# A change to a kernel

A Trainium2 kernel in raw Bass. Each change is traced through the code before it is run; then its result is given, and at the end why.

## The inputs

The reference program's inputs, by name, type and shape:

~~~text
L0_attn_x: float32 [1, 2048, 128]
L0_attn_W_disp: float32 [128, 256]
L0_attn_W_val: float32 [128, 128]
L0_attn_rel_pos_emb: float32 [64, 16]
L0_attn_W_strain: float32 [16, 16]
L0_attn_W_pos: float32 [16, 16]
L0_attn_W_bond: float32 [16, 1]
L0_attn_W_dmg: float32 [16, 16]
L0_attn_b_dmg: float32 [16]
L0_attn_W_dmg_out: float32 [16, 1]
L0_attn_b_dmg_out: float32 [1]
L0_attn_W_cproj: float32 [128, 128]
L0_ffn_m1: float32 [128, 64]
L0_ffn_m2: float32 [64, 8, 64]
L0_ffn_mb: float32 [8, 64]
L0_ffn_w1: float32 [128, 8, 64]
L0_ffn_w2: float32 [64, 8, 128]
L0_ffn_b2: float32 [128]
L1_attn_in_proj_w: float32 [512, 128]
L1_attn_out_proj_w: float32 [128, 256]
L1_attn_conv_w_f: float32 [256, 4]
L1_attn_conv_b_f: float32 [256]
L1_attn_x_proj_w_f: float32 [40, 256]
L1_attn_dt_proj_w_f: float32 [256, 8]
L1_attn_dt_proj_b_f: float32 [256]
L1_attn_A_log_f: float32 [256, 16]
L1_attn_D_f: float32 [256]
L1_attn_conv_w_r: float32 [256, 4]
L1_attn_conv_b_r: float32 [256]
L1_attn_x_proj_w_r: float32 [40, 256]
L1_attn_dt_proj_w_r: float32 [256, 8]
L1_attn_dt_proj_b_r: float32 [256]
L1_attn_A_log_r: float32 [256, 16]
L1_attn_D_r: float32 [256]
L1_ffn_Wg: float32 [128, 128]
L1_ffn_bg: float32 [128]
L1_ffn_We: float32 [8, 128, 128]
L1_ffn_be: float32 [8, 128]
L2_attn_in_proj_w: float32 [384, 128]
L2_attn_in_proj_b: float32 [384]
L2_attn_out_proj_w: float32 [128, 128]
L2_attn_out_proj_b: float32 [128]
L2_attn_Qp_w: float32 [64, 128]
L2_attn_Qp_b: float32 [64]
L2_attn_Kp_w: float32 [64, 128]
L2_attn_Kp_b: float32 [64]
L2_attn_Vp_w: float32 [128, 128]
L2_attn_Vp_b: float32 [128]
L2_attn_lam: float32 []
L2_attn_ff1_w: float32 [512, 128]
L2_attn_ff1_b: float32 [512]
L2_attn_ff2_w: float32 [128, 512]
L2_attn_ff2_b: float32 [128]
L2_attn_ln1_g: float32 [128]
L2_attn_ln1_b: float32 [128]
L2_attn_ln2_g: float32 [128]
L2_attn_ln2_b: float32 [128]
L2_ffn_w1_w: float32 [512, 128]
L2_ffn_w1_s: float32 [512]
L2_ffn_w2_w: float32 [512, 128]
L2_ffn_w2_s: float32 [512]
L2_ffn_h1_w: float32 [512, 512]
L2_ffn_h1_s: float32 [512]
L2_ffn_h2_w: float32 [512, 512]
L2_ffn_h2_s: float32 [512]
L2_ffn_w3_w: float32 [128, 512]
L2_ffn_w3_s: float32 [128]
L3_attn_w_qkv: float32 [384, 128]
L3_attn_w_o: float32 [128, 128]
L3_ffn_w_gate: int32 [384, 128]
L3_ffn_w_up: int32 [384, 128]
L3_ffn_w_down: int32 [128, 384]
~~~

## The kernel

This version passes the check below. Parts that the changes do not touch are left out, as marked.

~~~python
from contextlib import ExitStack
import concourse.bass as bass
from concourse import mybir
P = 128
T = 2048
TB = T // P
C = 128
CH = 512
NCH = T // CH
F32 = mybir.dt.float32
BF16 = mybir.dt.bfloat16
I32 = mybir.dt.int32
# ... lines 13 to 18 left out
        self.eng, self.sem, self.n, self.base = eng, sem, 0, 0
# ... lines 20 to 23 left out
    def enter(self, i, per, first=0):
# ... lines 25 to 29 left out
class Room:
    def __init__(self, nc, ctx, tag):
        self.nc, self.ctx, self.tag = nc, ctx, tag
    def sb(self, name, shape, dt=F32):
        return self.ctx.enter_context(self.nc.sbuf_tensor(f"{self.tag}_{name}", shape, dt))
    def sem(self, name):
        return self.ctx.enter_context(self.nc.semaphore(f"{self.tag}_{name}"))
# ... lines 37 to 42 left out
    g.ident = r.sb("ident", [P, P])
    g.ones = r.sb("ones", [P, P])
    g.eps = r.sb("eps", [P, 1])
    g.ps = ctx.enter_context(nc.psum_tensor("ps", [P, 8 * CH], F32))
# ... lines 47 to 62 left out
def layernorm_transpose(nc, g, tag, load=None, src=None, affine=None, natural=None, transposed=True):
    src = g.X if src is None else src
    with ExitStack() as ctx:
# ... lines 66 to 73 left out
        steps, var_ready, std_ready = r.sem("steps"), r.sem("var_ready"), r.sem("std_ready")
# ... lines 75 to 78 left out
        with nc.Block() as block:
# ... lines 80 to 85 left out
            def _(dve):
# ... lines 87 to 103 left out
                for b in range(0, TB, 2):
                    ins = dve.tensor_scalar(xn[:, b, :], src[:, b, :], mv[:, b, 0:1], rs[:, b:b + 1], ALU.subtract, ALU.mult)
# ... lines 106 to 132 left out
def bond_attention(nc, g, I):
    NH, HS, BD, W = 16, 8, 16, 64
# ... lines 135 to 142 left out
    ND, NP_, NBT = 5, 3, 4
    D_AT = (3, 4, 5, 6, 7)
    RING = (4, 5, 6)
    VB = 7
    with ExitStack() as ctx:
        r = Room(nc, ctx, "l0a")
        A = r.sb("A", [P, 2, 2, PAD + T])
# ... lines 150 to 152 left out
        wv = r.sb("wv", [C, C])
# ... lines 154 to 162 left out
        with ExitStack() as ctx2:
# ... lines 164 to 171 left out
            wo = r2.sb("wo", [P, 2])
# ... lines 173 to 254 left out
        dd = r.sb("diff_dve", [P, ND, 4, CH])
# ... lines 256 to 258 left out
        E = r.sb("exps", [P, 4, W, HH])
# ... lines 260 to 262 left out
        O = r.sb("o", [P, 4, C])
        OT = r.sb("oT", [C, CH])
# ... lines 265 to 270 left out
        maxd, expd = r.sem("max_done"), r.sem("exp_done")
# ... lines 272 to 281 left out
        def slot(s):
# ... lines 283 to 289 left out
        def window(s):
            p, q, hf, dg, k, n = place(s)
            first = A[:, hf, k, q * CH + 16 * dg + n + 1:q * CH + 16 * dg + n + 2]
            return bass.AP(first.tensor, first.offset, [list(first.ap[0]), [4, 4], [1, CH]])
        with nc.Block() as block:
# ... lines 295 to 391 left out
            def _(dve):
# ... lines 393 to 396 left out
                def values_copy(q, shifted):
                    u = use("v", q, shifted)
                    dve.wait_ge(filled, u + 1)
                    src = bank(RING[u % len(RING)]).rearrange("p (b h e) -> p b h e", b=4, e=HS)
# ... lines 401 to 491 left out
                for s in range(NT):
# ... lines 493 to 503 left out
                    src = window(s)
                    if k == 0:
                        dve.tensor_tensor(out, src, bank(0).unsqueeze(1).broadcast_to([P, 4, CH]), ALU.subtract).then_inc(diff_dve, 1)
                    else:
                        for c in range(4):
                            d = 16 * dg + 4 * c + n
                            ins = dve.scalar_tensor_tensor(out[:, c, :], src[:, c, :], pos[:, d:d + 1], bank(1), ALU.add, ALU.subtract)
# ... lines 511 to 569 left out
def masked_ffn(nc, g, I):
# ... lines 571 to 573 left out
    with ExitStack() as ctx:
# ... lines 575 to 597 left out
        lr_ps, lr_sb, const, steps = r.sem("lr_in_psum"), r.sem("lr_copied"), r.sem("const_ready"), r.sem("steps")
        lgt, up, hot, tied, act_ready = r.sem("logits_in_psum"), r.sem("mid_in_psum"), r.sem("equal_found"), r.sem("priority_ready"), r.sem("mid_masked")
        tr, mt, yps, xad, eqd = r.sem("mid_transposed"), r.sem("midT_copied"), r.sem("y_in_psum"), r.sem("x_added"), r.sem("logits_read")
        xb = r.sem("x_biased")
        with nc.Block() as block:
# ... lines 603 to 614 left out
            def _(pe):
# ... lines 616 to 628 left out
                def back(b):
# ... lines 630 to 664 left out
            def _(dve):
# ... lines 666 to 668 left out
                def mask(b):
# ... lines 670 to 674 left out
                    ins = dve.tensor_tensor(grp(eq[:, b % 2, :]), lg, mx[:, b % 2, :].unsqueeze(2).broadcast_to([P, D1, D2]), ALU.is_equal)
# ... lines 676 to 688 left out
                def finish(b):
                    dve.wait_ge(yps, b + 1)
                    dve.tensor_tensor(g.X[:, b, :], g.X[:, b, :], g.ps[:, (6 + b % 2) * CH:(6 + b % 2) * CH + C], ALU.add).then_inc(xad, 1)
# ... lines 692 to 700 left out
def mamba(nc, g, I):
    DI, NS, KW, R = 256, 16, 4, 8
    HV = DI // P
# ... lines 704 to 706 left out
    with ExitStack() as ctx:
# ... lines 708 to 741 left out
        with ExitStack() as ctx1:
# ... lines 743 to 749 left out
            ed, ud, ld_, steps, asteps, dtd = r1.sem("exp_done"), r1.sem("u_done"), r1.sem("ln_done"), r1.sem("steps"), r1.sem("act_steps"), r1.sem("dt_done")
            aready, stored = r1.sem("a_exp"), r1.sem("bc_stored")
            with nc.Block() as block:
# ... lines 753 to 815 left out
                def _(dve):
# ... lines 817 to 821 left out
                    for n in range(2 * HV):
# ... lines 823 to 826 left out
                        for k in range(1, KW):
                            ins = dve.scalar_tensor_tensor(xc[:, i, h, :], xi[:, h, at[k]:at[k] + T], cw[:, i, h, k:k + 1], xc[:, i, h, :],
# ... lines 829 to 852 left out
        with ExitStack() as ctx2:
# ... lines 854 to 870 left out
            with nc.Block() as block:
# ... lines 872 to 912 left out
                def _(dve):
                    step = Steps(dve, s1)
                    def scan(m):
                        gr, i, half, n, h = place(m)
                        view = slice(None, None, -1) if i else slice(None)
                        first = 0.0 if gr % 2 == 0 else state[:, i, n * HV + h:n * HV + h + 1]
# ... lines 919 to 954 left out
        with ExitStack() as ctx3:
            r3 = Room(nc, ctx3, "l1o")
            sz = r3.sb("sz", [P, HV, T])
            zps, szd, gd, yps, xad = r3.sem("z_in_psum"), r3.sem("silu_done"), r3.sem("gated"), r3.sem("y_in_psum"), r3.sem("x_added")
# ... lines 959 to 990 left out
def gated_experts(nc, g, I):
    E = 8
    with ExitStack() as ctx:
# ... lines 994 to 997 left out
        be = r.sb("be", [E, C])
# ... lines 999 to 1017 left out
        const, steps, lps, sub, expd, hot = r.sem("const_ready"), r.sem("steps"), r.sem("logits_in_psum"), r.sem("max_subtracted"), r.sem("exp_done"), r.sem("expert_known")
        otr, ocp, zps, zrd, bps, bcp = r.sem("onehot_transposed"), r.sem("onehot_copied"), r.sem("z_in_psum"), r.sem("z_read"), r.sem("bias_in_psum"), r.sem("bias_copied")
        xad, yd, probd, psteps = r.sem("x_added"), r.sem("chosen_done"), r.sem("prob_ready"), r.sem("pool_steps")
        with nc.Block() as block:
            @block.gpsimd
            def _(pool):
# ... lines 1024 to 1026 left out
                for b in range(TB):
# ... lines 1028 to 1031 left out
                    pool.tensor_tensor(g.X[:, b, :], g.X[:, b, :], acc[:, b % 2, :], ALU.add).then_inc(xad, 1)
            @block.tensor
            def _(pe):
# ... lines 1035 to 1041 left out
                mm.then_inc(otr, 1)
# ... lines 1043 to 1054 left out
            def _(act):
                act.wait_ge(sub, 1)
                act.activation(ex[:, :, :], lg[:, :, :], ACT.Exp).then_inc(expd, 1)
                act.wait_ge(otr, 1)
                act.copy(ohT[:, :, :].rearrange("e b t -> e (b t)"), g.ps[0:E, T:2 * T]).then_inc(ocp, 1)
                for b in range(TB):
                    act.wait_ge(bps, b + 1)
                    if b >= 2:
                        act.wait_ge(xad, b - 1)
                    act.copy(acc[:, b % 2, :], g.ps[:, (4 + b % 2) * CH:(4 + b % 2) * CH + C]).then_inc(bcp, 1)
            @block.vector
            def _(dve):
                step = Steps(dve, steps)
                for q in range(NCH):
                    dve.wait_ge(lps, q + 1)
                    last = dve.tensor_tensor(lg[:, 4 * q:4 * q + 4, :], g.ps[:, q * CH:(q + 1) * CH].rearrange("p (b c) -> p b c", c=C),
                                             bg[:, :].unsqueeze(1).broadcast_to([P, 4, C]), ALU.add)
                step(last)
                bc = lambda v: v.unsqueeze(2).broadcast_to([P, TB, C])
# ... lines 1074 to 1077 left out
                step(dve.tensor_tensor(eq[:, :, :], eq[:, :, :], pri[:, :].unsqueeze(1).broadcast_to([P, TB, C]), ALU.mult))
# ... lines 1079 to 1081 left out
                dve.wait_ge(expd, 1)
                step(dve.tensor_reduce(pr[:, :], ex[:, :, :], AX, ALU.add))
                step(dve.reciprocal(pr[:, :], pr[:, :]))
                dve.sem_inc(probd, 1)
                for b in range(TB):
                    o = (b % 2) * 2 * CH
                    dve.wait_ge(zps, b + 1)
                    dve.tensor_tensor(z[:, b % 2, :, :], g.ps[:, o:o + 2 * CH].rearrange("p (e f) -> p e f", e=E),
                                      oh[:, b, :].unsqueeze(2).broadcast_to([P, E, C]), ALU.mult).then_inc(zrd, 1)
                    dve.wait_ge(zrd, b + 1)
# ... lines 1092 to 1098 stand in the diff
    KR = PR + 3
    G4 = NH // 4
    QC = 1024
    with ExitStack() as ctx:
        r = Room(nc, ctx, tag)
        Qs = r.sb("Qs", [KR, 2, 4, T], BF16)
        Ks = r.sb("Ks", [KR, 2, 4, T], BF16)
        stacked = [r.sem("stacked0"), r.sem("stacked1")]
# ... lines 1107 to 1112 stand in the diff
        over = rg.sb("over", [1, 1], I32)
        mp = rg.sb("guard_parts", [NH, 3, T], BF16)
        mparts = nc.dram_tensor(f"{tag}_mparts", [3, NH, T], BF16, kind="Internal").ap()
        def split_guard(dve, step, split):
            for p_ in range(3):
                step(dve.tensor_copy(mp[:, p_, :], mT[:, :]))
                if p_ < 2:
                    step(dve.tensor_tensor(mT[:, :], mT[:, :], mp[:, p_, :], ALU.subtract))
            dve.sem_inc(split, 1)
# ... lines 1122 to 1126 left out
        def stack(sp, i, hg, slot, sem):
            heads = slice(hg * 4 * HS, (hg + 1) * 4 * HS)
            for a in range(3):
                for b in range(3):
                    rows = slice((3 * a + b) * HS, (3 * a + b + 1) * HS)
                    dst, part = ((Qs, a), (Ks, b))[i]
                    sp.dma_start(dst[rows, slot, :, :], parts[i, part, heads, :].rearrange("(h e) t -> e h t", e=HS)).then_inc(sem, 16)
        def stack_guard(sp, hg, slot, sem):
            sp.dma_start(Qs[PR:KR, slot, :, :], mparts[:, hg * 4:hg * 4 + 4, :]).then_inc(sem, 16)
        with ExitStack() as ctx1:
            r1 = Room(nc, ctx1, tag + "p")
# ... lines 1138 to 1144 stand in the diff
            qps, qcp, steps, split, stored = r1.sem("qk_in_psum"), r1.sem("qk_copied"), r1.sem("steps"), r1.sem("split"), [r1.sem("parts_stored0"), r1.sem("parts_stored1")]
            vps, vcp, onesd, ones_in = r1.sem("v_in_psum"), r1.sem("v_copied"), r1.sem("ones_ready"), r1.sem("ones_stacked")
            squared, selr, nps, kmd, und, ups = r1.sem("squared"), r1.sem("head_rows"), r1.sem("norms_in_psum"), r1.sem("kmax_done"), r1.sem("guard_done"), r1.sem("guards_in_row")
            gsplit, gstored = r1.sem("guard_split"), r1.sem("guard_stored")
            with nc.Block() as block:
                @block.gpsimd
                def _(pool):
                    pool.memset(sel[:, :], 1.0).then_inc(selr, 1)
                    pool.wait_ge(selr, 1)
                    pool.affine_select(out=sel[:, :], in_=sel[:, :], compare_op=ALU.is_ge, fill=0.0, base=0, pattern=[[-HS, NH]],
                                       channel_multiplier=1).then_inc(selr, 1)
                    pool.wait_ge(selr, 2)
                    pool.affine_select(out=sel[:, :], in_=sel[:, :], compare_op=ALU.is_ge, fill=0.0, base=HS - 1, pattern=[[HS, NH]],
                                       channel_multiplier=-1).then_inc(selr, 1)
                @block.tensor
                def _(pe):
                    for i in range(2):
                        for q in range(NCH):
                            mm = pe.matmul(g.ps[:, i * T + q * CH:i * T + (q + 1) * CH], wqkv[:, i, :], g.hT[:, q * CH:(q + 1) * CH],
# ... lines 1164 to 1166 left out
                    for i in (1, 2):
# ... lines 1168 to 1170 left out
                        for q in range(NCH):
                            mm = pe.matmul(g.ps[0:NH, T + q * CH:T + (q + 1) * CH], sel[:, :], sq[:, q * CH:(q + 1) * CH], start=True, stop=True)
# ... lines 1173 to 1177 left out
                    pe.matmul(g.ps[0:1, T:T + NH], kmax[:, 1:2], g.ident[0:NH, 0:NH], start=True, stop=True).then_inc(ups, 1)
                @block.scalar
                def _(act):
                    for i, s in enumerate((q_scale, k_scale)):
                        act.wait_ge(qps, i + 1)
                        b = 0.0 if bias is None else bias[i]
                        act.activation(f32[:, i, :], g.ps[:, i * T:(i + 1) * T], ACT.Identity, bias=b, scale=s).then_inc(qcp, 1)
                    for n, (i, s) in enumerate(((1, k_scale), (0, q_scale))):
# ... lines 1186 to 1188 left out
                        act.activation(sq[:, :], g.ps[:, i * T:(i + 1) * T], ACT.Square, bias=b, scale=s).then_inc(squared, 1)
                    act.wait_ge(nps, 2)
                    act.activation(mT[:, :], g.ps[0:NH, T:2 * T], ACT.Sqrt, scale=kmax[:, 0:1]).then_inc(und, 1)
                @block.vector
                def _(dve):
# ... lines 1194 to 1196 left out
                    for i in range(2):
                        dve.wait_ge(qcp, i + 1)
                        for q in range(NCH):
                            cols = slice(q * CH, (q + 1) * CH)
# ... lines 1201 to 1208 left out
                        if i == 0:
                            dve.wait_ge(nps, 1)
                            dve.tensor_reduce(kmax[:, 0:1], g.ps[0:NH, T:2 * T], AX, ALU.max).then_inc(kmd, 1)
# ... lines 1212 to 1214 left out
                    dve.sem_inc(und, 1)
# ... lines 1216 to 1224 left out
                    else:
                        for b in range(TB):
                            ins = dve.tensor_tensor(Va[:, b, :, 0:HS], g.ps[:, b * P:(b + 1) * P].rearrange("p (h e) -> p h e", e=HS),
# ... lines 1228 to 1230 left out
                def _(sp):
                    sp.wait_ge(onesd, 1)
                    sp.dma_start(Ks[PR:KR, :, :, :].rearrange("p s h t -> p (s h) t"),
                                 onesb[:, :].unsqueeze(1).broadcast_to([3, 2 * 4 * NCH, CH])).then_inc(ones_in, 16)
# ... lines 1235 to 1249 left out
        with ExitStack() as ctx2:
            r2 = Room(nc, ctx2, tag + "m")
            mx = r2.sb("mx", [P, NH, TB])
            sps, mxd, tr, steps, split, mst = r2.sem("scores_in_psum"), r2.sem("max_done"), r2.sem("max_transposed"), r2.sem("steps"), r2.sem("split"), r2.sem("max_stored")
            gstk = r2.sem("group_stacked")
            with nc.Block() as block:
                @block.tensor
                def _(pe):
                    flag = pe.value_load(over[0:1, 0:1], min_val=0, max_val=1)
                    with pe.If(flag > 0):
                        for k in range(2):
                            pe.wait_ge(stacked[k], STACK)
                        for h in range(NH):
                            if h % 4 == 0:
                                pe.wait_ge(gstk, 16 * 2 * 9 * (h // 4 + 1))
                            with pe.Fori(0, TB // 2) as j:
                                for k in range(2):
# ... lines 1267 to 1270 left out
                                    mm.then_inc(sps, 1)
                        pe.wait_ge(mxd, NH * TB + 2)
                        for b in range(TB):
                            mm = pe.transpose(g.ps[0:NH, b * P:(b + 1) * P], mx[:, :, b], g.ident[:, :])
                        mm.then_inc(tr, 1)
                @block.vector
                def _(dve):
                    flag = dve.value_load(over[0:1, 0:1], min_val=0, max_val=1)
                    with dve.If(flag > 0):
                        dve.sem_inc(mxd, 2)
                        for h in range(NH):
                            with dve.Fori(0, TB // 2) as j:
                                for k in range(2):
                                    dve.wait_ge(sps, j * 2 + (h * TB + k + 1))
                                    dve.tensor_reduce(mx[:, h, bass.ds(j * 2 + k, 1)], g.ps[:, k * T:(k + 1) * T], AX, ALU.max, negate=True).then_inc(mxd, 1)
                        dve.wait_ge(tr, 1)
                        step = Steps(dve, steps)
                        step(dve.tensor_copy(mT[:, :], g.ps[0:NH, 0:T]))
                        split_guard(dve, step, split)
                @block.sync
                def _(sp):
                    flag = sp.value_load(over[0:1, 0:1], min_val=0, max_val=1)
                    with sp.If(flag > 0):
                        for k in range(2):
                            sp.wait_ge(stacked[k], STACK)
                        for hg in range(G4):
                            if hg:
                                sp.wait_ge(mxd, hg * 4 * TB + 2)
                            for i in range(2):
                                stack(sp, i, hg, 0, gstk)
                        store_guard(sp, split, mst)
                        for i in range(2):
                            stack(sp, i, 0, 0, gstk)
                        for slot in range(2):
                            stack_guard(sp, slot, slot, gstk)
                        sp.wait_ge(gstk, 16 * (2 * 9 * (G4 + 1) + 2))
        ctxg.close()
        with ExitStack() as ctx3:
# ... lines 1309 to 1347 stand in the diff
                            mm = pe.matmul(g.ps[:, slot * QC + c * CH:slot * QC + (c + 1) * CH],
                                           Ks[:, hg % 2, j, kt * P:(kt + 1) * P],
                                           Qs[:, hg % 2, j, qc * QC + c * CH:qc * QC + (c + 1) * CH], start=True, stop=True)
                        mm.then_inc(sps, 1)
                    def values(n, c):
                        seg, kt = divmod(n, TB)
                        hg = seg // NQ
                        if c == 0:
                            pe.wait_ge(expd, 4 * n + 4)
                        if kt == 0 and seg:
                            pe.wait_ge(accr[c], seg)
                        for j in range(4):
                            mm = pe.matmul(g.ps[32 * j:32 * j + HS + 1, ACC + c * CH:ACC + (c + 1) * CH],
# ... lines 1361 to 1438 stand in the diff
    SPREAD = 90.0
    with ExitStack() as ctx:
        r = Room(nc, ctx, "cut")
        at = r.sb("at", [P, 2, TB])
        lo = r.sb("lo", [P, 2, TB])
        hi = r.sb("hi", [P, 2, TB])
        w = r.sb("width", [P, 2, TB])
# ... lines 1446 to 1454 left out
        steps, sdr, probe, counted, okd, okps = r.sem("steps"), r.sem("std_ready"), r.sem("probe_ready"), r.sem("act_counted"), r.sem("rows_ok"), r.sem("ok_in_psum")
        with nc.Block() as block:
            @block.scalar
            def _(act):
                act.activation(sd[:, :], var, ACT.Sqrt).then_inc(sdr, 1)
                with act.Fori(0, ITERS) as i:
                    for b in range(A, TB):
# ... lines 1462 to 1465 left out
                        act.activation(junka[:, b % 2, :], E[:, b, :], ACT.Sign, bias=nt[:, b:b + 1], accum_out=at[:, 1, b:b + 1]).then_inc(counted, 1)
                    act.wait_ge(counted, i * A + A)
            @block.vector
            def _(dve):
# ... lines 1470 to 1481 left out
                with dve.Fori(0, ITERS) as i:
# ... lines 1483 to 1490 left out
                    dve.sem_inc(probe, 1)
# ... lines 1492 to 1522 left out
def find_rest(dve, steps, E, cut, need, room, found, kept):
    rest, top, place, drop = room
    step = Steps(dve, steps)
# ... lines 1526 to 1528 left out
    for b in range(TB):
        e = E[:, b, :]
        below = rest[:, b % 2, :]
        if b >= 2:
            dve.wait_ge(kept, b - 1)
# ... lines 1534 to 1537 left out
        dve.sem_inc(found, 1)
def keep_by_bisection(dve, steps, E, kk, room, kept):
# ... lines 1540 to 1542 left out
    step = Steps(dve, steps)
# ... lines 1544 to 1549 left out
    with dve.Fori(0, ITERS) as i:
# ... lines 1551 to 1570 left out
    dve.sem_inc(kept, TB)
def dual_attention(nc, g, I):
    R, DFF = 64, 512
    K = DFF // P
    KEEP = max(1, int(T * 0.2))
    with ExitStack() as ctx:
        r = Room(nc, ctx, "l2a")
        dense = r.sb("dense", [P, TB, C])
# ... lines 1579 to 1584 stand in the diff
            bqk = r0.sb("bqk", [P, 2])
            bv = r0.sb("bv", [P, C])
            def load(sp, s):
                sp.dma_start(w[:, :, :].rearrange("c i o -> c (i o)"), I["L2_attn_in_proj_wT"]).then_inc(s, 16)
                sp.dma_start(bqk[:, :], I["L2_attn_in_proj_b"][0:2 * C].rearrange("(i p) -> p i", p=P), allow_slow_non_contiguous=True).then_inc(s, 16)
                sp.dma_start(bv[:, :], I["L2_attn_in_proj_b"][2 * C:3 * C].rearrange("(a c) -> a c", a=1).broadcast_to([P, C])).then_inc(s, 16)
                sp.dma_start(bp[:, 0:1], I["L2_attn_Qp_b"].rearrange("(p a) -> p a", a=1), allow_slow_non_contiguous=True).then_inc(s, 16)
                sp.dma_start(bp[:, 1:2], I["L2_attn_Kp_b"].rearrange("(p a) -> p a", a=1), allow_slow_non_contiguous=True).then_inc(s, 16)
                sp.dma_start(lam[:, 0:1], I["L2_attn_lam"].rearrange("(p a) -> p a", a=1).broadcast_to([P, 1]), allow_slow_non_contiguous=True).then_inc(s, 16)
                return 6
            layernorm_transpose(nc, g, "ln4", load)
            prep = r0.sem("bias_scaled")
            QS = 8 ** -0.5
            with nc.Block() as block:
                @block.vector
                def _(dve):
                    dve.tensor_scalar(bqk[:, 0:1], bqk[:, 0:1], QS, None, ALU.mult).then_inc(prep, 1)
                    dve.tensor_scalar(bp[:, 0:1], bp[:, 0:1], R ** -0.5, None, ALU.mult)
                    dve.tensor_scalar(lam[:, 1:2], lam[:, 0:1], -1.0, None, ALU.mult).then_inc(prep, 1)
                @block.scalar
# ... lines 1605 to 1622 stand in the diff
                def _(sp):
                    rest_loads = 0
                    def ld(dst, src, slow=False):
                        nonlocal rest_loads
                        rest_loads += 1
                        sp.dma_start(dst, src, allow_slow_non_contiguous=slow).then_inc(rest, 16)
                    sp.dma_start(wo[:, :], I["L2_attn_out_proj_wT"]).then_inc(first, 16)
                    for i, nm in enumerate(("out_proj_b", "Vp_b", "ff2_b", "ln1_g", "ln1_b", "ln2_g", "ln2_b")):
                        v = I["L2_attn_" + nm].rearrange("(a c) -> a c", a=1).broadcast_to([P, C])
                        if i == 0:
                            sp.dma_start(rows[:, i, :], v).then_inc(first, 16)
                        else:
                            ld(rows[:, i, :], v)
                    ld(wp[:, 0, :], I["L2_attn_Qp_wT"])
                    ld(wp[:, 1, :], I["L2_attn_Kp_wT"])
                    ld(wv[:, :], I["L2_attn_Vp_wT"])
                    ld(f1[:, :], I["L2_attn_ff1_wT"])
                    ld(f2[:, :, :], I["L2_attn_ff2_wT"].rearrange("(k p) c -> p k c", p=P))
                    ld(b1[:, :], I["L2_attn_ff1_b"].rearrange("(k p) -> p k", p=P), slow=True)
# ... lines 1642 to 1661 stand in the diff
            V = r1.sb("V", [P, TB, C])
            mx = r1.sb("mx", [P, TB])
            Z = r1.sb("Z", [P, TB])
            ssum = r1.sb("ssum", [P, TB])
            st = r1.sb("bn", [P, TB, 2, 6])
            mv = r1.sb("meanvar", [P, TB, 2])
            cut = r1.sb("cut", [P, TB])
            need = r1.sb("need", [P, TB])
            general = r1.sb("general", [1, 1], I32)
            with ExitStack() as ctx2:
                r2 = Room(nc, ctx2, "l2q")
                qk = r2.sb("qk", [P, 2, T])
                zero, qps, qcp, vps, vcp = r2.sem("zeroed"), r2.sem("qk_in_psum"), r2.sem("qk_copied"), r2.sem("v_in_psum"), r2.sem("v_copied")
                sps, mxd, exd = r2.sem("scores_in_psum"), r2.sem("max_done"), r2.sem("exp_done")
                smp = r2.sem("sampled")
                with nc.Block() as block:
                    @block.gpsimd
                    def _(pool):
                        pool.memset(qk[R:P, :, :], 0.0).then_inc(zero, 1)
                    @block.tensor
                    def _(pe):
                        for i in range(2):
                            for q in range(NCH):
                                mm = pe.matmul(g.ps[0:R, i * T + q * CH:i * T + (q + 1) * CH], wp[:, i, :], g.hT[:, q * CH:(q + 1) * CH],
# ... lines 1686 to 1688 left out
                        for b in range(TB):
                            mm = pe.matmul(g.ps[:, b * P:(b + 1) * P], g.hT[:, b * P:(b + 1) * P], wv[:, :], start=True, stop=True)
# ... lines 1691 to 1693 left out
                        for b in range(TB):
# ... lines 1695 to 1702 left out
                            mm.then_inc(sps, 1)
                    @block.scalar
                    def _(act):
                        for i, s in enumerate((R ** -0.5, 1.0)):
                            act.wait_ge(qps, i + 1)
                            act.activation(qk[0:R, i, :], g.ps[0:R, i * T:(i + 1) * T], ACT.Identity, bias=bp[:, i:i + 1], scale=s).then_inc(qcp, 1)
# ... lines 1709 to 1714 left out
                    def _(dve):
                        dve.wait_ge(vps, 1)
                        dve.tensor_tensor(V[:, :, :], g.ps[:, 0:T].rearrange("p (b c) -> p b c", c=C),
                                          rows[:, 1, :].unsqueeze(1).broadcast_to([P, TB, C]), ALU.add).then_inc(vcp, 1)
                        def sample(b):
                            dve.wait_ge(exd, b + 1)
                            for k in range(2):
                                ins = dve.bn_stats(st[:, b, k, :], E[:, b, k * (T // 2):(k + 1) * (T // 2):2])
                            ins.then_inc(smp, 1)
                        for b in range(TB):
                            dve.wait_ge(sps, b + 1)
# ... lines 1726 to 1734 left out
            with ExitStack() as ctx3:
                r3 = Room(nc, ctx3, "l2v")
                NPT = 3
                pT = r3.sb("pT", [P, NPT, CH])
# ... lines 1739 to 1743 left out
                kept, found, summed, gsteps, fsteps = r3.sem("rows_kept"), r3.sem("rest_found"), r3.sem("rows_summed"), r3.sem("general_steps"), r3.sem("fast_steps")
                tr, pcp, ops, ocp, otr, fin, steps, rsr = r3.sem("p_transposed"), r3.sem("p_copied"), r3.sem("values_done"), r3.sem("values_copied"), r3.sem("values_transposed"), r3.sem("sparse_done"), r3.sem("steps"), r3.sem("str")
                with nc.Block() as block:
                    @block.tensor
                    def _(pe):
                        def back(q):
# ... lines 1750 to 1756 left out
                        def turn(n):
                            q, kt = divmod(n, TB)
# ... lines 1759 to 1766 left out
                        def weigh(n):
                            q, kt = divmod(n, TB)
# ... lines 1769 to 1810 left out
                    def _(dve):
# ... lines 1812 to 1822 left out
                        for q in range(NCH):
                            dve.wait_ge(otr, q + 1)
                            for j in range(4):
                                b = 4 * q + j
                                ins = dve.scalar_tensor_tensor(dense[:, b, :], g.ps[:, (6 + q % 2) * CH + j * P:(6 + q % 2) * CH + (j + 1) * P],
                                                               ssum[:, b:b + 1], dense[:, b, :], ALU.mult, ALU.add)
                            ins.then_inc(fin, 1)
        with ExitStack() as ctx4:
# ... lines 1831 to 1833 left out
            tr, add, fps, rel, yps, yd = r4.sem("src_transposed"), r4.sem("src_added"), r4.sem("ff_in_psum"), r4.sem("relu_done"), r4.sem("y_in_psum"), r4.sem("y_done")
# ... lines 1835 to 1882 left out
def ternary_ffn(nc, g, I):
    H = 512
    K = H // P
    with ExitStack() as ctx:
# ... lines 1887 to 1910 left out
        yps, ysc, xad = r.sem("y_in_psum"), r.sem("y_scaled"), r.sem("x_added")
        N1 = K * NCH
        with nc.Block() as block:
            @block.tensor
            def _(pe):
# ... lines 1916 to 1925 left out
                for layer in range(2):
                    src = a if layer == 0 else b_
# ... lines 1928 to 1977 left out
def int8_ffn(nc, g, I):
    H = 384
    K = H // P
    import numpy as np
    SCALE = float(np.float32(1.0 / 127.0))
    with ExitStack() as ctx:
# ... lines 1984 to 1998 left out
        yps, xad = r.sem("y_in_psum"), r.sem("x_added")
        N1 = K * NCH
        with nc.Block() as block:
            @block.tensor
            def _(pe):
                def down(t):
                    pe.wait_ge(had, K * (t // 4 + 1))
                    if t >= 2:
                        pe.wait_ge(xad, t - 1)
# ... lines 2008 to 2010 left out
                    mm.then_inc(yps, 1)
# ... lines 2012 to 2032 left out
            def _(dve):
# ... lines 2034 to 2040 left out
                for t in range(TB):
                    dve.wait_ge(yps, t + 1)
                    dve.tensor_tensor(g.X[:, t, :], g.X[:, t, :], g.ps[:, (4 + t % 2) * CH:(4 + t % 2) * CH + C], ALU.add).then_inc(xad, 1)
def plain_attention(nc, g, I):
    S = T
    with ExitStack() as ctx:
        r = Room(nc, ctx, "l3a")
        w = r.sb("wqkv", [C, 3, C])
        wo = r.sb("wo", [C, C])
        def load(sp, s):
            sp.dma_start(w[:, :, :].rearrange("c i o -> c (i o)"), I["L3_attn_w_qkvT"]).then_inc(s, 16)
# ... lines 2052 to 2073 stand in the diff
                                      g.ps[:, T + q * CH:T + (q + 1) * CH].rearrange("p (b c) -> p b c", c=C), ALU.add).then_inc(xad, 1)
def store_output(nc, g, out):
    with ExitStack() as ctx:
        r = Room(nc, ctx, "out")
        stored = r.sem("stored")
        with nc.Block() as block:
            @block.sync
            def _(sp):
# ... lines 2082 to 2090 left out
def build_program(nc, I, out, layers=LAYERS):
    g = Shared()
    with ExitStack() as ctx:
        setup_shared(nc, ctx, g, I["L0_attn_x"])
        for i, layer in enumerate(layers):
# ... lines 2096 to 2123 left out
    I = {k[3:]: nc.dram_tensor(k, a.shape, mybir.dt.from_np(a.dtype), kind="ExternalInput").ap() for k, a in arrays.items()}
# ... lines 2125 to 2128 left out
~~~

## The check

Each version is built for the chip and then run in the instruction-level simulator with its race detector on. The run must end, and the outputs must be finite and agree with the reference within bounds. A version can fail by a data race, a semaphore race, a deadlock, NaN or inf, wrong values, a read of memory that it has not written, or a refusal by the build. The simulator fills memory that was never written with NaN and refuses most reads of bytes that still belong to an earlier tile.

## Change 1, to the kernel above

~~~diff
--- before.py
+++ after.py
@@ -1092,7 +1092,7 @@
                     if b >= 2:
                         dve.wait_ge(xad, b - 1)
                     dve.tensor_reduce(y[:, b % 2, :], z[:, b % 2, :, :].rearrange("p e f -> p f e"), AX, ALU.add).then_inc(yd, 1)
-def head_attention(nc, g, tag, wqkv, bias, q_scale, k_scale, out_scale, O):
+def head_attention(nc, g, tag, wqkv, bias, q_scale, k_scale, out_scale, OT):
     BOUND = 40.0
     NH, HS = 16, 8
     PR = 9 * HS
@@ -1107,6 +1107,7 @@
         STACK = 16 * (2 * 9 + 1)
         Va = r.sb("Va", [P, TB, NH, HS + 1])
         parts = nc.dram_tensor(f"{tag}_parts", [2, 3, P, T], BF16, kind="Internal").ap()
+        sums = nc.dram_tensor(f"{tag}_sums", [NH, HS + 1, T], F32, kind="Internal").ap()
         ctxg = ctx.enter_context(ExitStack())
         rg = Room(nc, ctxg, tag + "g")
         mT = rg.sb("guard", [NH, T])
@@ -1138,7 +1139,7 @@
             f32 = r1.sb("f32", [P, 2, T])
             pt = r1.sb("pt", [P, 2, 3, CH], BF16)
             onesb = r1.sb("onesb", [3, CH], BF16)
-            sq = O[:, :, :].rearrange("p b c -> p (b c)")
+            sq = OT
             sel = r1.sb("head_of_row", [P, NH])
             kmax = r1.sb("kmax", [NH, 2])
             umax = r1.sb("umax", [1, NH + 1])
@@ -1309,39 +1310,26 @@
             r3 = Room(nc, ctx3, tag + "e")
             NPT, NST = 8, 3
             pT = r3.sb("pT", [P, NPT, QC])
-            oT = r3.sb("oT", [P, QC])
-            rc = r3.sb("rc", [P, 4, 4])
+            oT = r3.sb("oT", [P, 2, QC])
+            den = r3.sb("denominators", [C, 2, QC])
             sps, expd, accr = r3.sem("scores_in_psum"), r3.sem("exp_done"), [r3.sem("acc_read0"), r3.sem("acc_read1")]
             pvd = [r3.sem("pv_done0"), r3.sem("pv_done1")]
-            otr, xrd, steps, azero = r3.sem("o_transposed"), r3.sem("o_read"), r3.sem("steps"), r3.sem("acc_zeroed")
+            steps, azero, kept, back = r3.sem("steps"), r3.sem("acc_zeroed"), r3.sem("sums_stored"), [r3.sem("sums_loaded0"), r3.sem("sums_loaded1")]
             ACC = NST * QC
             SEG = TB * 4
             NQ = T // QC
             NSEG = G4 * NQ
-            XKT = (4, 6)
-            XTURN = [4 * kt + i for i, kt in enumerate(XKT)]
-            TURNS = SEG + 2
-            assert TURNS % NST == 0 and QC == 2 * CH
-            def turn_of(kt, j):
-                return 4 * kt + j + sum(kt >= x for x in XKT)
+            assert QC == 2 * CH
             with nc.Block() as block:
                 @block.tensor
                 def _(pe):
-                    def slot_free(seg, turn):
-                        before = seg * TURNS + turn - NST
-                        s_, t_ = divmod(before, TURNS)
-                        if before < 0 or (t_ in XTURN and s_ == 0):
-                            return
-                        if t_ in XTURN:
-                            pe.wait_ge(xrd, 2 * (s_ - 1) + XTURN.index(t_) + 1)
-                        else:
-                            pe.wait_ge(expd, s_ * SEG + t_ - sum(t_ > x for x in XTURN) + 1)
                     def scores(n, j):
                         seg, kt = divmod(n, TB)
                         hg, qc = divmod(seg, NQ)
-                        turn = turn_of(kt, j)
+                        turn = 4 * n + j
                         slot = turn % NST
-                        slot_free(seg, turn)
+                        if turn >= NST:
+                            pe.wait_ge(expd, turn - NST + 1)
                         if kt == 0 and qc == 0 and j == 0:
                             pe.wait_ge(stacked[hg % 2], STACK * (hg // 2 + 1))
                         for c in range(QC // CH):
@@ -1361,78 +1349,62 @@
                                            Va[:, kt, hg * 4 + j, :], pT[:, (4 * n + j) % NPT, c * CH:(c + 1) * CH],
                                            start=(kt == 0), stop=(kt == TB - 1))
                         mm.then_inc(pvd[c], 1)
-                    def sums_back(seg, i, slot):
-                        pe.wait_ge(accr[i], seg + 1)
-                        for b in range(4):
-                            mm = pe.transpose(g.ps[:, slot * QC + b * P:slot * QC + (b + 1) * P], oT[:, i * CH + b * P:i * CH + (b + 1) * P],
-                                              g.ident[:, :])
-                        mm.then_inc(otr, 1)
                     pe.wait_ge(azero, 1)
                     for j in range(4):
                         scores(0, j)
                     for n in range(NSEG * TB):
-                        seg, kt = divmod(n + 1, TB)
-                        more = n + 1 < NSEG * TB
-                        if more and seg and kt in XKT:
-                            i = XKT.index(kt)
-                            slot_free(seg, XTURN[i])
-                            sums_back(seg - 1, i, XTURN[i] % NST)
                         for c in range(2):
-                            if more:
+                            if n + 1 < NSEG * TB:
                                 scores(n + 1, 2 * c)
                                 scores(n + 1, 2 * c + 1)
                             values(n, c)
-                    pe.wait_ge(expd, NSEG * SEG)
-                    for i in range(2):
-                        sums_back(NSEG - 1, i, i)
                 @block.sync
                 def _(sp):
-                    for hg in range(2, G4):
-                        sp.wait_ge(expd, (hg - 1) * NQ * SEG)
-                        for i in range(2):
-                            stack(sp, i, hg, hg % 2, stacked[hg % 2])
-                        stack_guard(sp, hg, hg % 2, stacked[hg % 2])
+                    for seg in range(NSEG):
+                        hg, qc = divmod(seg, NQ)
+                        if qc == 0 and 1 <= hg < G4 - 1:
+                            sp.wait_ge(expd, hg * NQ * SEG)
+                            for i in range(2):
+                                stack(sp, i, hg + 1, (hg + 1) % 2, stacked[(hg + 1) % 2])
+                            stack_guard(sp, hg + 1, (hg + 1) % 2, stacked[(hg + 1) % 2])
+                        cols = slice(qc * QC, (qc + 1) * QC)
+                        for c in range(2):
+                            sp.wait_ge(accr[c], seg + 1)
+                        for j in range(4):
+                            sp.dma_start(sums[hg * 4 + j, :, cols], oT[32 * j:32 * j + HS + 1, seg % 2, :]).then_inc(kept, 16)
+                        sp.wait_ge(kept, 16 * 4 * (seg + 1))
+                        rows = slice(hg * 4 * HS, (hg + 1) * 4 * HS)
+                        sp.dma_start(OT[rows, cols], sums[hg * 4:hg * 4 + 4, 0:HS, cols]).then_inc(back[seg % 2], 16)
+                        sp.dma_start(den[rows, qc, :], sums[hg * 4:hg * 4 + 4, HS:HS + 1, cols].broadcast_to([4, HS, QC])).then_inc(back[seg % 2], 16)
                 @block.scalar
                 def _(act):
-                    with act.Fori(0, NSEG // 2) as pair:
-                        for u in range(2 * TB):
-                            odd, kt = divmod(u, TB)
-                            for j in range(4):
-                                slot = turn_of(kt, j) % NST
-                                act.wait_ge(sps, pair * (2 * SEG) + (odd * SEG + 4 * kt + j + 1))
-                                if j == 0:
-                                    act.wait_ge(pvd[1], pair * (2 * TB) + (odd * TB + kt + 1))
-                                act.activation(pT[:, (4 * kt + j) % NPT, :], g.ps[:, slot * QC:(slot + 1) * QC], ACT.Exp).then_inc(expd, 1)
+                    for n in range(NSEG * TB):
+                        for j in range(4):
+                            turn = 4 * n + j
+                            slot = turn % NST
+                            act.wait_ge(sps, turn + 1)
+                            if j == 0 and turn >= NPT:
+                                act.wait_ge(pvd[1], (turn - NPT) // 4 + 1)
+                            act.activation(pT[:, turn % NPT, :], g.ps[:, slot * QC:(slot + 1) * QC], ACT.Exp).then_inc(expd, 1)
                 @block.vector
                 def _(dve):
                     step = Steps(dve, steps)
                     dve.memset(g.ps[:, ACC:ACC + QC], 0.0).then_inc(azero, 1)
-                    dve.sem_inc(pvd[1], NPT // 4)
-                    def finish(seg, i, slot):
+                    def finish(seg):
                         hg, qc = divmod(seg, NQ)
-                        dve.wait_ge(otr, 2 * seg + i + 1)
-                        o = g.ps[:, slot * QC:slot * QC + CH].rearrange("p (b j e) -> p b j e", b=4, e=32)
-                        b0 = qc * (QC // P) + 4 * i
-                        step(dve.reciprocal(rc[:, :, :], o[:, :, :, HS]))
-                        for j in range(4):
-                            h = hg * 4 + j
-                            ins = dve.scalar_tensor_tensor(O[:, b0:b0 + 4, h * HS:(h + 1) * HS], o[:, :, j, 0:HS], out_scale,
-                                                           rc[:, :, j].unsqueeze(2).broadcast_to([P, 4, HS]), ALU.mult, ALU.mult)
-                        step(ins)
-                        dve.sem_inc(xrd, 1)
+                        rows, cols = slice(hg * 4 * HS, (hg + 1) * 4 * HS), slice(qc * QC, (qc + 1) * QC)
+                        dve.wait_ge(back[seg % 2], 32 * (seg // 2 + 1))
+                        step(dve.reciprocal(den[rows, qc, :], den[rows, qc, :]))
+                        step(dve.scalar_tensor_tensor(OT[rows, cols], OT[rows, cols], out_scale, den[rows, qc, :], ALU.mult, ALU.mult))
                     for seg in range(NSEG):
+                        if seg >= 2:
+                            dve.wait_ge(kept, 16 * 4 * (seg - 1))
+                        for c in range(2):
+                            dve.wait_ge(pvd[c], (seg + 1) * TB)
+                            dve.tensor_copy(oT[:, seg % 2, c * CH:(c + 1) * CH], g.ps[:, ACC + c * CH:ACC + (c + 1) * CH]).then_inc(accr[c], 1)
                         if seg:
-                            for i in range(2):
-                                finish(seg - 1, i, XTURN[i] % NST)
-                        for c in range(2):
-                            dve.wait_ge(pvd[c], (seg + 1) * TB + (NPT // 4 if c else 0))
-                            dve.tensor_copy(oT[:, c * CH:(c + 1) * CH], g.ps[:, ACC + c * CH:ACC + (c + 1) * CH]).then_inc(accr[c], 1)
-                    for i in range(2):
-                        finish(NSEG - 1, i, i)
-def transpose_blocks(pe, g, src, first, sem):
-    for b in range(TB):
-        mm = pe.transpose(g.ps[:, first + b * P:first + (b + 1) * P], src[:, b, :], g.ident[:, :])
-    mm.then_inc(sem, 1)
+                            finish(seg - 1)
+                    finish(NSEG - 1)
 def find_cut(nc, g, E, kk, Z, var, cut, need, general):
     ITERS, A = 6, TB // 2
     AIM = kk - 4.4
@@ -1579,6 +1551,15 @@
         bp = r.sb("bp", [R, 2])
         lam = r.sb("lam", [P, 2])
         sc = r.sb("sc", [P, 2])
+        wo = r.sb("wo", [C, C])
+        wp = r.sb("wp", [C, 2, R])
+        wv = r.sb("wv", [C, C])
+        rows = r.sb("rows", [P, 7, C])
+        f1 = r.sb("f1", [C, DFF])
+        f2 = r.sb("f2", [P, K, C])
+        b1 = r.sb("b1", [P, K])
+        ctxo = ctx.enter_context(ExitStack())
+        OT = Room(nc, ctxo, "l2").sb("OT", [C, T])
         with ExitStack() as ctx0:
             r0 = Room(nc, ctx0, "l2h")
             w = r0.sb("wqkv", [C, 3, C])
@@ -1605,18 +1586,10 @@
                 def _(act):
                     act.wait_ge(prep, 2)
                     act.activation(sc[:, :], lam[:, :], ACT.Sigmoid)
-            head_attention(nc, g, "l2m", w, (bqk[:, 0:1], bqk[:, 1:2], bv[:, :]), QS, 1.0, 1.0, dense)
-        wo = r.sb("wo", [C, C])
-        wp = r.sb("wp", [C, 2, R])
-        wv = r.sb("wv", [C, C])
-        rows = r.sb("rows", [P, 7, C])
-        f1 = r.sb("f1", [C, DFF])
-        f2 = r.sb("f2", [P, K, C])
-        b1 = r.sb("b1", [P, K])
+            head_attention(nc, g, "l2m", w, (bqk[:, 0:1], bqk[:, 1:2], bv[:, :]), QS, 1.0, 1.0, OT)
         with ExitStack() as ctx0:
             r0 = Room(nc, ctx0, "l2o")
-            OT = r0.sb("OT", [C, T])
-            tr, cp, yps, dd = r0.sem("o_transposed"), r0.sem("o_copied"), r0.sem("y_in_psum"), r0.sem("dense_done")
+            yps, dd = r0.sem("y_in_psum"), r0.sem("dense_done")
             first, rest = r0.sem("projection_loaded"), r0.sem("rest_loaded")
             with nc.Block() as block:
                 @block.sync
@@ -1642,20 +1615,17 @@
                     sp.wait_ge(rest, 16 * rest_loads)
                 @block.tensor
                 def _(pe):
-                    transpose_blocks(pe, g, dense, 0, tr)
                     pe.wait_ge(first, 32)
-                    pe.wait_ge(cp, 1)
                     for b in range(TB):
                         pe.matmul(g.ps[:, T + b * P:T + (b + 1) * P], OT[:, b * P:(b + 1) * P], wo[:, :], start=True, stop=True).then_inc(yps, 1)
                 @block.vector
                 def _(dve):
-                    dve.wait_ge(tr, 1)
-                    dve.tensor_copy(OT[:, :], g.ps[:, 0:T]).then_inc(cp, 1)
                     dve.wait_ge(first, 32)
                     for q in range(NCH):
                         dve.wait_ge(yps, 4 * q + 4)
                         dve.tensor_tensor(dense[:, 4 * q:4 * q + 4, :], g.ps[:, T + q * CH:T + (q + 1) * CH].rearrange("p (b c) -> p b c", c=C),
                                           rows[:, 0, :].unsqueeze(1).broadcast_to([P, 4, C]), ALU.add).then_inc(dd, 1)
+        ctxo.close()
         with ExitStack() as ctx1:
             r1 = Room(nc, ctx1, "l2s")
             E = r1.sb("E", [P, TB, T])
@@ -2052,22 +2022,17 @@
             sp.dma_start(wo[:, :], I["L3_attn_w_oT"]).then_inc(s, 16)
             return 2
         layernorm_transpose(nc, g, "ln6", load)
-        O = r.sb("O", [P, TB, C])
+        OT = r.sb("OT", [C, T])
         hid = C ** -0.5
-        head_attention(nc, g, "l3h", w, None, hid * 8 ** -0.5, hid, hid * (S / (S - 1.0) ** 0.5) * S ** -0.5 * hid, O)
-        OT = r.sb("OT", [C, T])
-        tr, cp, yps, xad = r.sem("o_transposed"), r.sem("o_copied"), r.sem("y_in_psum"), r.sem("x_added")
+        head_attention(nc, g, "l3h", w, None, hid * 8 ** -0.5, hid, hid * (S / (S - 1.0) ** 0.5) * S ** -0.5 * hid, OT)
+        yps, xad = r.sem("y_in_psum"), r.sem("x_added")
         with nc.Block() as block:
             @block.tensor
             def _(pe):
-                transpose_blocks(pe, g, O, 0, tr)
-                pe.wait_ge(cp, 1)
                 for b in range(TB):
                     pe.matmul(g.ps[:, T + b * P:T + (b + 1) * P], OT[:, b * P:(b + 1) * P], wo[:, :], start=True, stop=True).then_inc(yps, 1)
             @block.vector
             def _(dve):
-                dve.wait_ge(tr, 1)
-                dve.tensor_copy(OT[:, :], g.ps[:, 0:T]).then_inc(cp, 1)
                 for q in range(NCH):
                     dve.wait_ge(yps, 4 * q + 4)
                     dve.tensor_tensor(g.X[:, 4 * q:4 * q + 4, :], g.X[:, 4 * q:4 * q + 4, :],
~~~

### Trace

1. Hunks in order.
 - Signature: `O` becomes `OT`, [C, T], the transposed output.
 - New DRAM tensor `sums`, [NH, 9, T] F32.
 - `sq` becomes `OT` instead of a view of `O`.
 - ctx3: `oT` becomes [P, 2, QC], `den` [C, 2, QC] replaces `rc`; `otr` and `xrd` go; `kept` and `back[0..1]` arrive; the extra transpose turns go, so turn = 4n+j.
 - PE: `sums_back` and `slot_free` removed. SP: one loop over segments does the stacking, stores `oT`, loads `OT` and `den`. ACT: unrolled. DVE: `finish` rewritten.
 - `transpose_blocks` removed. dual_attention: weight tiles moved ahead; `OT` under `ctxo`, closed after the projection. plain_attention: `O` and the transposes removed.

2. Score slots, three slots of 1024 columns (banks 0-5), ACC in banks 6-7. `if turn >= NST: pe.wait_ge(expd, turn - NST + 1)`. Turn 3 reuses slot 0 and needs expd >= 1, the exp of turn 0. Turn 4 needs 2; turn 511 needs 509, which covers turn 508, the same slot (508 % 3 = 1, 511 % 3 = 1). ACT waits `sps, turn + 1` and reads slot turn % 3. Producer and consumer agree, and with no transposes borrowing slots, the dropped `xrd` wait has nothing left to protect.

3. pT ring of 8. ACT at turn 8 waits pvd[1] >= (8-8)//4+1 = 1, so values(0,1) is over. At turn 12: 2. At turn 508: 126, i.e. n = 125, and slots 4..7 were last filled for n = 125. Values for c=0 precede c=1 on PE, whose matmuls complete in program order per the Trainium skill's TensorE page. The removed `dve.sem_inc(pvd[1], NPT // 4)` goes with the removed offset in the DVE wait: both now use plain (seg+1)*16. Consistent.

4. Can PE and ACT lock? PE issues turns 0-3 (turn 3 needs expd 1), then turns 4, 5 (2, 3), values(0,0) needing expd 4, then turns 6, 7 (4, 5), values(0,1). ACT turns 0-7 need only sps. ACT turn 8 needs pvd[1] >= 1, posted by values(0,1), which stands before PE's turn 11 needing expd 9. The last trip n = 127 has no scores ahead and needs expd 512. It advances throughout.

5. Accumulator hand-over. DVE waits pvd[c] >= (seg+1)*16, copies bank 6+c to `oT[:, seg % 2, ...]`, increments accr[c]. PE at kt 0 of seg waits `accr[c], seg`. No bank 6/7 overlap of two engines. Rows 9..31 of each quadrant hold zeros from the memset, so the 128-partition copy reads written data.

6. Is `oT` overwritten under its store? At seg 2 half 0 is rewritten; DVE first waits `kept, 16 * 4 * (seg - 1)` = 64, which is the four stores of seg 0. At seg 7: 384, segments 0-5. SP issues seg 1's stores only after it waited kept >= 64 itself, so no later increment can fill that count. Neither a data race nor an ambiguous count.

7. Store then load through DRAM. The DMA page says two DMAs of one queue are not ordered; the load of `sums` comes after `sp.wait_ge(kept, 16 * 4 * (seg + 1))`, all four heads. Columns and heads loaded are just those stored: heads 4hg..4hg+3, rows 0..7 and row 8.

8. `back`: two DMAs of 16 per segment, alternating semaphores. finish(0) waits 32 on back[0], finish(2) 64, finish(6) 128; finish(7) waits 128 on back[1]. Could seg 2's loads fill seg 0's count? They need accr >= 3, posted by DVE copies that follow finish(0) in DVE order (finish(0) sits in iteration 1). Ordered.

9. finish: `den[rows, qc, :]` reciprocal, inside `step`, then `OT*out_scale*den`, again in `step`. Rows start at 0, 32, 64 or 96 in both SBUF inputs, so both lie in one quadrant. Each (hg, qc) piece of OT and den is written once by DMA and later by DVE, no overlap between segments. Row index hg*32 + j*8 + e matches the old column h*HS + e. Denominator is column 8 of Va, as `o[:, :, :, HS]` was.

10. SP merged loop: could stacking now come too late? Seg 2: expd >= 128, stack hg 2 into slot 0. PE needs it at scores(64), asked before values(63). SP reaches seg 2 after accr >= 2, posted when values(31) is done; scores(32) uses hg 1, already stacked outside this block. Seg 4: expd >= 256, stack hg 3, SP past accr >= 4, needed by scores(96). DVE in between waits kept and back of earlier segments only. STACK counts unchanged: 18 + 1 DMAs. No cycle; expd >= 128 shows every score of hg 0 has read slot 0.

11. DMA shapes. `OT[rows, cols]` is [32, 1024], the source [4, 8, 1024]; `den` likewise with a zero-step source dim. Is differing shape refused? The unchanged load `Ks[...]` [3, 8, 2048] from [3, 32, 512] differs in shape with equal counts and passes. Here the SBUF side keeps partitions in dim 0 as written; the factored dims are on the DRAM side, and a source may repeat. The match across the partition dim itself is not shown by that precedent, a residual risk. Last dims are contiguous.

12. Space at L2's ctx3, KiB: X 8, hT 8 (assumed from use), ident and ones 1, dense 8, weights about 9, OT 8, w and bv 2, Qs and Ks 64, Va 9, pT 32, oT 8, den 8: about 165, plus hidden shared tiles, against 208. ctx1 holds f32 16, pt 6, guard tiles 20 in place of 48, less. `ctxo.close()` frees OT, the topmost tile, before the 128 KiB E, so that phase is as before.

13. `sq = OT`: [128, 2048], written by `act.activation(sq[:, :], ...)` and read by `sel` matmuls in ctx1's block; OT is not touched again until ctx3. Hidden lines 1186-1188 cannot be judged.

14. Callers: the projection reads `OT[:, b*P:(b+1)*P]` after the attention block ends, with finish(7) the last DVE work. The dropped waits tr and cp guarded only the removed transpose and copy. `pe.wait_ge(first, 32)` still covers wo; dense is fully written over four q before its later reads. wo, rows and the rest are loaded in the same block as before, only placed earlier. plain_attention still loads wo in its `load`.

15. Nothing found fails. The riskiest new access is the DRAM round trip feeding `den` and `OT`, closed by the kept wait of 64*(seg+1) and the back wait of 32*(seg//2+1). The remaining doubt is the builder's matching of [32, 1024] to [4, 8, 1024]. The forecast is a pass.

Verdict before the run: it passes the check (chance of passing: 80 in 100).

### Result

The version passed the check. It also gave the right result on a Trainium2 chip.

## Why change 1 passed

A near version failed with a semaphore race:

~~~text
SemaphoreRace: SP (I-13881) increments semaphore 132:l2me_sums_loaded from 32 to 48 and is not ordered after DVE (I-15141)'s wait for it >= 32, which can be met by SP (I-13872) (incremented it to 16), SP (I-13873) (incremented it to 32) and also by SP (I-13873) (incremented it to 32) and this update: on hardware the wait may pass after either.
~~~

From that version to this one:

~~~diff
--- before.py
+++ after.py
@@ -1315,5 +1315,5 @@
             sps, expd, accr = r3.sem("scores_in_psum"), r3.sem("exp_done"), [r3.sem("acc_read0"), r3.sem("acc_read1")]
             pvd = [r3.sem("pv_done0"), r3.sem("pv_done1")]
-            steps, azero, kept, back = r3.sem("steps"), r3.sem("acc_zeroed"), r3.sem("sums_stored"), r3.sem("sums_loaded")
+            steps, azero, kept, back = r3.sem("steps"), r3.sem("acc_zeroed"), r3.sem("sums_stored"), [r3.sem("sums_loaded0"), r3.sem("sums_loaded1")]
             ACC = NST * QC
             SEG = TB * 4
@@ -1375,6 +1375,6 @@
                         sp.wait_ge(kept, 16 * 4 * (seg + 1))
                         rows = slice(hg * 4 * HS, (hg + 1) * 4 * HS)
-                        sp.dma_start(OT[rows, cols], sums[hg * 4:hg * 4 + 4, 0:HS, cols]).then_inc(back, 16)
-                        sp.dma_start(den[rows, qc, :], sums[hg * 4:hg * 4 + 4, HS:HS + 1, cols].broadcast_to([4, HS, QC])).then_inc(back, 16)
+                        sp.dma_start(OT[rows, cols], sums[hg * 4:hg * 4 + 4, 0:HS, cols]).then_inc(back[seg % 2], 16)
+                        sp.dma_start(den[rows, qc, :], sums[hg * 4:hg * 4 + 4, HS:HS + 1, cols].broadcast_to([4, HS, QC])).then_inc(back[seg % 2], 16)
                 @block.scalar
                 def _(act):
@@ -1394,5 +1394,5 @@
                         hg, qc = divmod(seg, NQ)
                         rows, cols = slice(hg * 4 * HS, (hg + 1) * 4 * HS), slice(qc * QC, (qc + 1) * QC)
-                        dve.wait_ge(back, 32 * (seg + 1))
+                        dve.wait_ge(back[seg % 2], 32 * (seg // 2 + 1))
                         step(dve.reciprocal(den[rows, qc, :], den[rows, qc, :]))
                         step(dve.scalar_tensor_tensor(OT[rows, cols], OT[rows, cols], out_scale, den[rows, qc, :], ALU.mult, ALU.mult))
~~~

The place most likely to break is the DRAM round trip that feeds `OT` and `den`, because two loads per segment signal DVE while the next segment's loads may already be in flight. The lines that keep it right are `.then_inc(back[seg % 2], 16)` and `dve.wait_ge(back[seg % 2], 32 * (seg // 2 + 1))`.

With the single `back`, the message shows DVE's wait for 32 met either by the first two increments (to 16, then 32) or by the second of them and a third (from 32 to 48), without the first. The third is segment 1's `OT` load, the next DMA that SP issues on `back` after segment 0's two. SP's segment 1 work waits for `accr[c], seg + 1` = 2, and DVE posts that before `finish(0)`. So segment 1's loads need not wait for `finish(0)`, SP does not wait on `back` for segment 0's loads before it issues them, and their partial increments could stand in for segment 0's. The Trainium skill's DMA page gives this rule: two DMAs in flight on one semaphore can satisfy a count before the earlier one has landed.

With two semaphores, the next increment of `back[0]` belongs to segment 2. Its loads need accr 3, posted in DVE's iteration 2, after `finish(0)` ran in iteration 1. The two loads within one segment share a semaphore, but the wait asks for their full sum, 32, so both must have landed.

The trace in hindsight. The forecast was right. Step 8 decided it: it asked whether segment 2's loads could fill segment 0's count and closed that with accr >= 3 after `finish(0)`. Step 6 holds as well: its 384 at seg 7 is 64 * 6, and SP's own wait on `kept` keeps a later store from filling the count. The result settles step 11's doubt about matching [32, 1024] with [4, 8, 1024]. Step 12 rested on assumed sizes for tiles not printed, and step 13 left lines unjudged.

To carry over. When a loop adds DMA loads whose completion another engine awaits by count, trip by trip, check whether the next trip's loads can start both before that wait passes and before the loads it counts have completed; if so, give each in-flight trip its own semaphore, or make the issuing engine wait for the earlier loads first.
